# A change to a kernel

A Trainium2 kernel in raw Bass. Each change is traced through the code before it is run; then its result is given, and at the end why.

## The inputs

From the reference program:

~~~python
kernel_name = 'mk_conv_attn_hybrid_d2_conv_nhwc256_r4_e3a4cd'
~~~

The reference program's inputs, by name, type and shape:

~~~text
x: float32 [8, 56, 56, 64]
L0_conv_W1: float32 [32, 64, 4]
L0_conv_B1: float32 [32, 4]
L0_conv_G1: float32 [32, 4]
L0_conv_Be1: float32 [32, 4]
L0_conv_M1: float32 [32, 4]
L0_conv_V1: float32 [32, 4]
L0_conv_W2: float32 [32, 3, 3, 4, 4]
L0_conv_B2: float32 [32, 4]
L0_conv_G2: float32 [32, 4]
L0_conv_Be2: float32 [32, 4]
L0_conv_M2: float32 [32, 4]
L0_conv_V2: float32 [32, 4]
L0_conv_W3: float32 [32, 4, 64]
L0_conv_B3: float32 [32, 64]
L0_conv_G3: float32 [32, 64]
L0_conv_Be3: float32 [32, 64]
L0_conv_M3: float32 [32, 64]
L0_conv_V3: float32 [32, 64]
L1_attn_W_qkv: float32 [192, 64]
L1_attn_W_proj: float32 [64, 64]
L1_attn_b_proj: float32 [64]
L1_attn_temperature: float32 [1]
L1_ffn_W_gat: float32 [64, 16]
L1_ffn_att_src: float32 [4, 4]
L1_ffn_att_dst: float32 [4, 4]
L1_ffn_b_gat: float32 [16]
L1_ffn_ln_gamma: float32 [16]
L1_ffn_ln_beta: float32 [16]
L1_ffn_W1: float32 [4, 64, 128]
L1_ffn_b1: float32 [4, 128]
L1_ffn_W2: float32 [4, 128, 64]
L1_ffn_b2: float32 [4, 64]
L1_ffn_edge_index: int32 [2, 262144]
~~~

## The kernel

This version passes the check below. Parts that the changes do not touch are left out, as marked.

~~~python
from contextlib import ExitStack
import numpy as np
import concourse.bass as bass
from concourse import mybir
F32 = mybir.dt.float32
BF16 = mybir.dt.bfloat16
I32 = mybir.dt.int32
ALU = mybir.AluOpType
ACT = mybir.ActivationFunctionType
AX = mybir.AxisListType
N, H, W, C = 8, 56, 56, 64
PATHS, DP = 32, 4
CHUNKS = PATHS * C // 128
ROWS = 8
TILES = H // ROWS
PIX = ROWS * W
SUB = 4
TOK = PIX // SUB
TOKENS = N * H * W
# ... lines 20 to 31 left out
PH, PW = H + 2 * HALO, W + 2 * HALO
def ahead(n, t, k):
    return n + (t + k) // TILES, (t + k) % TILES
def wait(eng, semaphore, value):
    if not isinstance(value, int) or value > 0:
        eng.wait_ge(semaphore, value)
class Link:
    def __init__(self, eng, semaphore):
        self.eng, self.semaphore, self.n = eng, semaphore, 0
# ... lines 41 to 44 left out
class Strip:
    def __init__(self, turn, par):
        self.turn, self.par, self.i = turn, par, turn * 2 + par
# ... lines 48 to 69 left out
EDGES = 262144
EF = EDGES // 128
LOW = EF // 128
# ... lines 73 to 84 left out
MISS = float(1 << 20)
HIDE = 1.0e30
FC = 128
NFC = EF // FC
HOT = 8
AHEAD = 4
STATE = 2 * GHEADS + GH
ZT = 512
STACK = 9 * 2 * DP
REST_AT, LAST_PART_AT = 0, 3
SORT_SLOTS = (4, 5, 6, 7, 8, 9, 10, 11, 12)
TAPS_AT = (4, 5, 6, 7, 8, 9, 10, 11, 12)
FOLD_AT, TURN_AT, PROJECT_AT = 0, 2, 13
SORT_FIRST = 44
def clear(nc, semaphores):
    with nc.Block() as block:
        @block.gpsimd
        def _(pool):
# ... lines 103 to 112 stand in the diff
        self.plan.append(("negate", 4, 2, 4))
        for k in range(1, all_bits + 1):
            if k > col_bits:
                self.plan.append(("turn", 0))
                self.plan += [("compare", LOW << (j - col_bits)) for j in range(k - 1, col_bits - 1, -1)]
                self.plan.append(("turn", 1))
            self.plan += [("compare", 1 << j) for j in range(min(k, col_bits) - 1, -1, -1)]
            if k < col_bits - 1:
                self.plan.append(("negate", 4 << k, 1 << k, 3 << k))
            elif k == col_bits - 1:
                self.plan += [("negate", EF, EF // 2, EF), ("sign", 0)]
            elif k < all_bits:
                self.plan.append(("sign", k - col_bits + 1))
# ... lines 126 to 138 stand in the diff
                v = x[:].rearrange("p (n q) -> p n q", q=size)[:, :, a:b]
                dve.tensor_scalar(v, v, -1.0, None, ALU.mult).then_inc(self.stepped, 1)
            elif kind == "sign":
                dve.tensor_scalar(x[:], x[:], self.psign[:, args[0]:args[0] + 1], None, ALU.mult).then_inc(self.stepped, 1)
            else:
                src = x[:].rearrange("p (n two d) -> p n two d", two=2, d=args[0])
                dst = y[:].rearrange("p (n two d) -> p n two d", two=2, d=args[0])
                if half == 0:
# ... lines 147 to 186 stand in the diff
        semaphores = []
        def sem(name):
            semaphores.append(ctx.enter_context(nc.semaphore(name)))
            return semaphores[-1]
        ident = sb("c_ident", [128, 128])
        pathmask = sb("c_pathmask", [128, PATHS])
        fold = sb("c_fold", [128, C])
        w1 = sb("c_w1", [C, 128])
        w2c = sb("c_w2c", [128, 9, DP])
        w2 = sb("c_w2", [128, 9, 128])
        w3c = sb("c_w3c", [128, C])
        pair = sb("c_pair", [128, 2])
        w3m = sb("c_w3m", [128, 2, C]); w3r = sb("c_w3r", [128, 2, C])
        w3p = sb("c_w3p", [128, 3, 2 * C], BF16)
        w3 = sb("c_w3", [STACK, CHUNKS, 2 * C], BF16)
        bn1 = sb("c_bn1", [128, 5])
        bn2 = sb("c_bn2", [128, 5])
        bn3 = sb("c_bn3", [128, 5, CHUNKS])
# ... lines 205 to 211 left out
        wqkv = sb("c_wqkv", [C, 3 * C])
        qscale = sb("c_qscale", [128, 1])
        zero = sb("c_zero", [C, PH * PW // 2])
        x_tok = sb("x_tok", [TOK, TILES, SUB, C])
        x_ch = sb("x_ch", [C, TILES, PIX])
        h1 = sb("h1", [128, H + 2, W + 2])
        h2 = sb("h2", [128, 3, PIX])
        h2r = sb("h2r", [128, PIX])
        h2p = sb("h2p", [128, 3, 3, PIX], BF16)
        stack = [sb(f"stack{k}", [STACK, CHUNKS, PIX], BF16) for k in range(3)]
        acc = sb("acc", [128, 3, PIX])
        usum = sb("usum", [TOK, SUB, C])
        t1 = sb("t1", [TOK, TILES, SUB, C])
        cen = sb("cen", [TOK, SUB, C])
        sq = sb("sq", [TOK, SUB, C])
        z = sb("z", [TOK, TILES, SUB, C])
        stat = sb("stat", [TOK, TILES, 6, SUB])
        z_ch = sb("z_ch", [C, TILES, PIX])
# ... lines 230 to 244 stand in the diff
        prep = sem("prep")
        prep_sqrt = sem("prep_sqrt")
        weights = sem("weights")
        a1_ready = sem("a1_ready"); h1_done = sem("h1_done")
        c_ready = sem("c_ready"); h2_done = sem("h2_done")
        e_ready = sem("e_ready"); stt_done = sem("stt_done")
        f_ready = sem("f_ready"); u_done = sem("u_done"); t1_done = sem("t1_done")
        ln_step = sem("ln_step"); var_done = sem("var_done"); std_done = sem("std_done"); z_done = sem("z_done")
        zt_ready = sem("zt_ready"); zt_done = sem("zt_done")
        qkv_ready = sem("qkv_ready"); qk_done = sem("qk_done"); v_done = sem("v_done")
        t1_stored = [sem(f"t1_stored{t}") for t in range(TILES)]
        qkv_stored = [sem(f"qkv_stored{t}") for t in range(TILES)]
        zero_set = sem("zero_set"); pad_stored = sem("pad_stored")
        x_view = io["x"].rearrange("n (t s r) w c -> n t (r w) s c", t=TILES, s=SUB)
        t1_view = t1_dram.rearrange("(n t s p) c -> n t p s c", n=N, t=TILES, s=SUB)
        xc_view = io["x_ch"].rearrange("c n (t q) -> n t c q", t=TILES)
        N_CONST = 13
        SLOT = (0, 1, 0, 1, 0, 1, 2)
        assert len(SLOT) == TILES
        stacked = [sem(f"stacked{t}") for t in range(TILES)]
        parts_out = [sem(f"parts_out{t}") for t in range(TILES)]; w3_out = sem("w3_out")
        parts_dram = nc.dram_tensor("scratch_parts", [3, 128, 3, PIX], BF16, kind="Internal").ap()
        w3_dram = nc.dram_tensor("scratch_w3", [128, 3, 2 * C], BF16, kind="Internal").ap()
        w3_in = sem("w3_in"); part_done = [sem(f"part_done{k}") for k in range(2)]; rest_done = sem("rest_done"); split_done = sem("split_done")
        by_chunk = lambda a: a.rearrange("(c k) x -> k c x", c=CHUNKS)
        HC = 2 * DP
        with nc.Block() as block:
            @block.sync
            def _(sp):
                loads = [(ident[:], io["ident"]), (pathmask[:], io["pathmask"]), (fold[:], io["fold"]),
# ... lines 275 to 282 left out
                for dst, src in loads:
                    sp.dma_start(dst, src).then_inc(const_in, 16)
                assert len(loads) == N_CONST
                for t in range(TILES):
                    load_x(0, t)
                for k, a in enumerate((sort_key, sort_other)):
                    sp.dma_start(a[:].bitcast(I32), io["edges"][k].rearrange("(p f) -> p f", p=128)).then_inc(edges_in, 16)
                sp.dma_start(signs[:], io["psign"]).then_inc(edges_in, 16)
                sp.wait_ge(zero_set, 1)
                for n in range(N):
                    for pad in (kpad_dram[:, n].rearrange("c y x -> c (y x)"),
                                vpad_dram[n].rearrange("y x c -> (y x c)").rearrange("(p q) -> p q", p=C)):
                        for half in range(2):
                            size = PH * PW // 2
                            sp.dma_start(pad[:, half * size:(half + 1) * size], zero[:]).then_inc(pad_stored, 16)
                sp.wait_ge(pad_stored, 64 * N)
                def stores(n, t):
                    g = n * TILES + t
                    sp.wait_ge(t1_done, g + 1)
                    sp.dma_start(t1_view[n, t], t1[:, t]).then_inc(t1_stored[t], 16)
                    sp.wait_ge(qk_done, g + 1)
                    y0 = HALO + ROWS * t
                    sp.dma_start(q_dram[:, n, PIX * t:PIX * (t + 1)], qk[0:C, t]).then_inc(qkv_stored[t], 16)
                    sp.dma_start(kpad_dram[:, n, y0:y0 + ROWS, HALO:HALO + W],
                                 qk[C:2 * C, t].rearrange("c (y x) -> c y x", x=W)).then_inc(qkv_stored[t], 16)
                    sp.wait_ge(v_done, g + 1)
                    for r in range(2):
                        sp.dma_start(vpad_dram[n, y0 + r:y0 + ROWS:2, HALO:HALO + W, :].rearrange("s x c -> x s c"),
                                     v[r * W:(r + 1) * W, t]).then_inc(qkv_stored[t], 16)
                def image(n, last):
                    for t in range(TILES):
                        if not last:
                            sp.wait_ge(u_done, n * TILES + t + 1)
                            load_x(n + 1, t)
                        stores(n, t)
                with sp.Fori(0, N - 1) as n:
                    image(n, False)
                image(N - 1, True)
                sp.wait_ge(stepped, sort.steps)
                sp.dma_start(sorted_dram, sort.result[:]).then_inc(sorted_out, 16)
                sp.wait_ge(sorted_out, 16)
                for t in range(TILES):
                    sp.wait_ge(t1_stored[t], 16 * N)
                    sp.wait_ge(qkv_stored[t], 64 * N)
            @block.gpsimd
# ... lines 328 to 334 stand in the diff
                pe.wait_ge(weights, 1)
                pe.wait_ge(prep_sqrt, 4)
                pe.wait_ge(zero_set, 2)
                pe.wait_ge(w3_in, 16 * 9)
                def reduce_1x1(n, t):
                    g = n * TILES + t
                    pe.wait_ge(x_loaded[t], 32 * (n + 1))
                    wait(pe, h1_done, g)
                    pe.matmul(psH1[:, 0:PIX], w1[:], x_ch[:, t], start=True, stop=True).then_inc(a1_ready, 1)
                def conv3(n, t):
                    g = n * TILES + t
                    def one(tap):
                        if tap == 0:
                            pe.wait_ge(h1_done, g + (2 if t < TILES - 1 else 1))
                            wait(pe, h2_done, g)
                        dy, dx = divmod(tap, 3)
                        m = pe.matmul(psH2[:, 0:PIX].rearrange("p (y x) -> p y x", x=W), w2[:, tap, :],
                                      h1[:, ROWS * t + dy:ROWS * (t + 1) + dy, dx:dx + W],
                                      start=(tap == 0), stop=(tap == 8))
                        if tap == 8:
                            m.then_inc(c_ready, 1)
                    return [lambda tap=tap: one(tap) for tap in range(9)]
                def expand(n, t, taps, others):
                    g = n * TILES + t
                    pe.wait_ge(stacked[t], 16 * 9 * (n + 1))
                    for c in range(CHUNKS):
                        wait(pe, stt_done, g * CHUNKS + c - 1)
                        pe.matmul(psE[c % 2][:, 0:PIX], w3[:, c, :], stack[SLOT[t]][:, c, :],
# ... lines 363 to 368 stand in the diff
                        taps.pop(0)()
                def to_tokens(n, t):
# ... lines 371 to 376 stand in the diff
                    m.then_inc(f_ready, 1)
                def z_to_channels(n, t):
                    g = n * TILES + t
                    pe.wait_ge(z_done, g + 1)
                    wait(pe, zt_done, g)
                    pe.sem_inc(passed, 1)
                    for s in range(SUB):
                        m = pe.transpose(psT[0:C, s * TOK:(s + 1) * TOK], z[:, t, s, :], ident[0:TOK, 0:TOK])
                    m.then_inc(zt_ready, 1)
                def project(n, t):
                    g = n * TILES + t
                    pe.wait_ge(zt_done, g + 1)
# ... lines 389 to 394 stand in the diff
                    m.then_inc(qkv_ready, 1)
                def image(n, first, last):
                    for t in range(TILES):
                        if not (last and t + 3 >= TILES):
                            reduce_1x1(*ahead(n, t, 3))
                        others = {}
                        if not (first and t == 0):
                            others[FOLD_AT] = lambda at=ahead(n, t, -1): to_tokens(*at)
                        if not (first and t <= 1):
                            others[TURN_AT] = lambda at=ahead(n, t, -2): z_to_channels(*at)
                            others[PROJECT_AT] = lambda at=ahead(n, t, -2): project(*at)
                        expand(n, t, [] if last and t + 2 >= TILES else conv3(*ahead(n, t, 2)), others)
                for t in range(3):
                    reduce_1x1(0, t)
# ... lines 409 to 418 stand in the diff
                    project(N - 1, t)
            @block.scalar
            def _(act):
                for k, (dst, src) in enumerate([(s1[:, 0:1], bn1[:, 4:5]), (s2[:, 0:1], bn2[:, 4:5]), (s3[:], bn3[:, 4, :]), (s3e[:], bn3e[:, 1, :])]):
                    act.wait_ge(prep, 1)
                    act.activation(dst, src, ACT.Sqrt).then_inc(prep_sqrt, 1)
                act.wait_ge(weights, 1)
                act.wait_ge(zero_set, 2)
                act.dma_start(w3_dram, w3p[:]).then_inc(w3_out, 16)
                act.wait_ge(w3_out, 16)
                for j in range(3):
                    for i in range(3):
                        at = (3 * j + i) * HC
                        act.dma_start(w3[at:at + HC], by_chunk(w3_dram[:, j])).then_inc(w3_in, 16)
                def h1_relu(n, t):
                    g = n * TILES + t
                    act.wait_ge(a1_ready, g + 1)
                    act.activation(h1[:, ROWS * t + 1:ROWS * (t + 1) + 1, 1:W + 1],
# ... lines 437 to 449 left out
                def stack_parts(n, t):
                    act.wait_ge(parts_out[t], 16 * (n + 1))
                    for j in range(3):
                        for i in range(3):
                            at = (3 * j + i) * HC
                            act.dma_start(stack[SLOT[t]][at:at + HC], by_chunk(parts_dram[SLOT[t], :, i])).then_inc(stacked[t], 16)
                def relu(n, t, first):
                    if not first:
                        act.wait_ge(t1_stored[t], 16 * n)
                    act.wait_ge(u_done, n * TILES + t + 1)
                    act.activation(t1[:, t], usum[:], ACT.Relu).then_inc(t1_done, 1)
# ... lines 461 to 464 left out
                def turned(n, t):
                    act.wait_ge(zt_ready, n * TILES + t + 1)
                    act.activation(z_ch[:, t], psT[0:C, 0:PIX], ACT.Copy).then_inc(zt_done, 1)
                def qkv(n, t, first):
# ... lines 469 to 479 left out
                    act.activation(v[:, t], psV[0:TOK, 0:SUB * C].rearrange("p (s c) -> p s c", c=C), ACT.Copy).then_inc(v_done, 1)
                def image(n, first, last):
                    for t in range(TILES):
                        if not (last and t + 3 >= TILES):
                            h1_relu(*ahead(n, t, 3))
                        if not (last and t + 1 >= TILES):
                            second_part(*ahead(n, t, 1))
                            store_parts(*ahead(n, t, 1))
                        if not (first and t == 0):
                            relu(*ahead(n, t, -1), first)
                        if not (first and t <= 1):
                            turned(*ahead(n, t, -2))
                        if not (last and t + 1 >= TILES):
                            stack_parts(*ahead(n, t, 1))
                        if not (first and t <= 1):
                            qkv(*ahead(n, t, -2), first)
                        if not (last and t + 2 >= TILES):
                            h2_relu(*ahead(n, t, 2))
                        if not (first and t == 0):
                            layernorm(*ahead(n, t, -1))
# ... lines 500 to 506 left out
                image(0, True, False)
                with act.Fori(1, N - 1) as n:
                    image(n, False, False)
                image(N - 1, False, True)
                turned(N - 1, TILES - 2)
                relu(N - 1, TILES - 1, False)
                qkv(N - 1, TILES - 2, False)
                layernorm(N - 1, TILES - 1)
                turned(N - 1, TILES - 1)
                qkv(N - 1, TILES - 1, False)
            @block.vector
            def _(dve):
# ... lines 519 to 556 left out
                LN_STEPS = 6
                def layernorm_ops(n, t):
                    g = n * TILES + t
                    at = lambda k: g * LN_STEPS + base + k
                    st = lambda j: stat[:, t, j]
                    bc = lambda j: stat[:, t, j].unsqueeze(2).to_broadcast([TOK, SUB, C])
                    def residual():
                        dve.wait_ge(f_ready, g + 1)
                        dve.tensor_tensor(usum[:], psF[0:TOK, 0:SUB * C].rearrange("p (s c) -> p s c", c=C),
                                          x_tok[:, t], ALU.add).then_inc(u_done, 1)
                    def total():
                        dve.wait_ge(t1_done, g + 1)
                        dve.tensor_reduce(st(0), t1[:, t], AX.X, ALU.add).then_inc(ln_step, 1)
                    def minus_mean():
                        dve.wait_ge(ln_step, at(1))
                        dve.tensor_scalar(st(1), st(0), -1.0 / C, None, ALU.mult).then_inc(ln_step, 1)
                    def center():
                        dve.wait_ge(ln_step, at(2))
                        dve.tensor_tensor(cen[:], t1[:, t], bc(1), ALU.add).then_inc(ln_step, 1)
                    def square():
                        dve.wait_ge(ln_step, at(3))
                        dve.tensor_tensor(sq[:], cen[:], cen[:], ALU.mult).then_inc(ln_step, 1)
                    def squares():
                        dve.wait_ge(ln_step, at(4))
                        dve.tensor_reduce(st(2), sq[:], AX.X, ALU.add).then_inc(ln_step, 1)
                    def variance():
                        dve.wait_ge(ln_step, at(5))
                        dve.tensor_scalar(st(3), st(2), 1.0 / C, LN_EPS, ALU.mult, ALU.add).then_inc(var_done, 1)
                    def inverse():
                        dve.wait_ge(std_done, g + 1)
                        dve.reciprocal(st(5), st(4)).then_inc(ln_step, 1)
                    def scale():
                        dve.wait_ge(ln_step, at(6))
                        dve.tensor_tensor(z[:, t], cen[:], bc(5), ALU.mult).then_inc(z_done, 1)
                    return [residual, total, minus_mean, center, square, squares, variance, inverse, scale]
                dve.wait_ge(edges_in, 48)
                dst = sort_other[:].bitcast(I32)
                dve.tensor_scalar(dst, dst, SRC_BITS, 1 << 30, ALU.logical_shift_left, ALU.bitwise_or).then_inc(built, 1)
# ... lines 595 to 608 stand in the diff
                    wait(dve, split_done, g)
                    dve.tensor_tensor(h2r[:], h2[:, SLOT[t]], h2p[:, SLOT[t], 0], ALU.subtract).then_inc(rest_done, 1)
                def last_part(n, t):
                    g = n * TILES + t
                    dve.wait_ge(part_done[1], g + 1)
                    dve.tensor_tensor(h2p[:, SLOT[t], 2], h2r[:], h2p[:, SLOT[t], 1], ALU.subtract).then_inc(split_done, 1)
                def tile(n, t, pending):
                    g = n * TILES + t
                    for c in range(CHUNKS):
                        for k, at in enumerate(SORT_SLOTS):
                            if at == c and g * len(SORT_SLOTS) + k in sort_at:
                                sort_at.pop(g * len(SORT_SLOTS) + k)()
                        if g + 1 < N * TILES:
                            if c == REST_AT:
                                rest(*ahead(n, t, 1))
                            if c == LAST_PART_AT:
                                last_part(*ahead(n, t, 1))
                        dve.wait_ge(e_ready, g * CHUNKS + c + 1)
# ... lines 627 to 633 left out
                        if c % 2 == 0 and c >= 2 or c >= 14:
                            if pending:
                                pending.pop(0)()
                    while pending:
                        pending.pop(0)()
                rest(0, 0)
                last_part(0, 0)
                for n in range(N):
                    for t in range(TILES):
                        tile(n, t, [] if n == 0 and t == 0 else layernorm_ops(*ahead(n, t, -1)))
                for op in layernorm_ops(N - 1, TILES - 1):
                    op()
                for at in sorted(sort_at):
                    sort_at[at]()
        clear(nc, semaphores)
def attention_phase(nc, io, t1_dram, q_dram, kpad_dram, vpad_dram, t2_dram):
    with ExitStack() as ctx:
        sb = lambda name, shape, dt=F32: ctx.enter_context(nc.sbuf_tensor(name, shape, dt))
        sb2 = lambda name, shape: [sb(f"{name}{i}", shape) for i in range(2)]
        ps = lambda name, shape: ctx.enter_context(nc.psum_tensor(name, shape, F32))
        semaphores = []
        def sem(name):
            semaphores.append(ctx.enter_context(nc.semaphore(name)))
            return semaphores[-1]
        ident = sb("a_ident", [128, 128])
# ... lines 659 to 665 left out
        t1 = sb2("t1", [TOK, 2, C])
# ... lines 667 to 675 left out
        psS = [ps(f"psS{i}", [128, 512]) for i in range(3)]
        psP = [ps(f"psP{i}", [128, 512]) for i in range(2)]
        psO = [ps(f"psO{i}", [128, 512]) for i in range(2)]
        psM = ps("psM", [128, 512])
# ... lines 680 to 692 left out
        t1_view = t1_dram.rearrange("(i r p) c -> i p r c", r=2, p=TOK)
        t2_view = t2_dram.rearrange("(i r p) c -> i p r c", r=2, p=TOK)
        consts = [(ident[:], "ident"), (headmask[0:C], "headmask"), (headmask[C:2 * C], "headmask"), (wproj[:], "wproj")]
        N_CONST = len(consts) + 1 + 2
        PAIRS = N * STRIPS // 2
        def windows(n, y):
            row = vpad_dram[n, bass.ds(y, 1)]
            return bass.AP(row.tensor, row.offset, [[C, WIN], [QCOLS * C, BLOCKS], [1, C]])
        def every_strip(eng, step):
            step(Strip(0, 0), True, False)
            step(Strip(0, 1), False, False)
            with eng.Fori(1, PAIRS - 1) as turn:
# ... lines 705 to 708 left out
        with nc.Block() as block:
            @block.sync
            def _(sp):
                for dst, name in consts:
                    sp.dma_start(dst, io[name]).then_inc(const_in, 16)
# ... lines 714 to 716 left out
                def loads(n, s, par, i):
                    wait(sp, s_ready, 3 * i - 3)
                    sp.dma_start(keys[par][0:C, :],
                                 kpad_dram[:, n, bass.ds(s * QROWS, WIN), :].rearrange("c y x -> c (y x)")).then_inc(kq_loaded[par], 16)
                    sp.dma_start(keys[par][C:KROWS, :], io["kfeat"][bass.ds(s, 1)].rearrange("o f x -> (o f) x")).then_inc(kq_loaded[par], 16)
                    wait(sp, exp_q, i - 1)
                    sp.dma_start(q[par][:], q_dram[:, n, bass.ds(s * SPIX, SPIX)]).then_inc(kq_loaded[par], 16)
                    wait(sp, pv_ready, 4 * i - 4)
# ... lines 725 to 729 left out
                with sp.Fori(1, STRIPS // 2) as pair:
                    for par in range(2):
                        loads(0, pair * 2 + par, par, pair * 2 + par)
                with sp.Fori(1, N) as n:
                    with sp.Fori(0, STRIPS // 2) as pair:
# ... lines 735 to 737 left out
            def _(pool):
# ... lines 739 to 741 left out
                def spread_q(st):
                    i, par = st.i, st.par
                    pool.wait_ge(kq_loaded[par], 48 * (st.turn + 1))
                    wait(pool, s_ready, 3 * i - 3)
# ... lines 746 to 749 left out
                def add_bias(st):
                    i, par = st.i, st.par
                    pool.wait_ge(t2a_done, i + 1)
                    wait(pool, t2_stored[par], 16 * (st.turn))
# ... lines 754 to 769 left out
            def _(pe):
                pe.wait_ge(const_in, 16 * N_CONST)
                def scores(st):
# ... lines 773 to 775 left out
                    for bank, (a, b) in enumerate(BANKS):
                        wait(pe, sub_done, 3 * i - 3 + bank + 1)
                        for blk in range(a, b):
                            x = blk * QCOLS
                            m = pe.matmul(psS[bank][:, (blk - a) * KEYS:(blk - a + 1) * KEYS],
# ... lines 781 to 784 left out
                def turn_probs(st):
                    i, par = st.i, st.par
                    for k, (a, b) in enumerate(GROUPS):
                        pe.wait_ge(exp_done, 3 * i + (1, 2, 3, 3)[k])
                        wait(pe, pt_done, 4 * i + k - 1)
                        for blk in range(a, b):
                            m = pe.transpose(psP[k % 2][0:KEYS, (blk - a) * 128:(blk - a + 1) * 128],
                                             prob[par][:, blk * KEYS:(blk + 1) * KEYS], ident[:])
                        m.then_inc(pt_ready, 1)
                def weigh_values(st):
                    i, par = st.i, st.par
                    pe.wait_ge(v_loaded[par], 16 * WIN * (st.turn + 1))
                    for k, (a, b) in enumerate(GROUPS):
                        pe.wait_ge(pt_done, 4 * i + k + 1)
                        wait(pe, own_done, 4 * i + k - 1)
# ... lines 800 to 803 left out
                def project(st):
                    i, par = st.i, st.par
                    pe.wait_ge(o_done, i + 1)
                    wait(pe, t2a_done, i)
# ... lines 808 to 822 left out
            def _(act):
                def exponentials(st):
                    i, par = st.i, st.par
                    for bank, (a, b) in enumerate(BANKS):
                        act.wait_ge(sub_done, 3 * i + bank + 1)
                        p = prob[par][:, a * KEYS:b * KEYS]
                        act.activation(p, p, ACT.Exp).then_inc(exp_done, 1)
                def copy_probs(st):
                    i, par = st.i, st.par
                    for k, (a, b) in enumerate(GROUPS):
                        act.wait_ge(pt_ready, 4 * i + k + 1)
                        if k == 0:
                            wait(act, pv_ready, 4 * i)
                        act.activation(prob_t[:, a:b, :], psP[k % 2][0:KEYS, 0:(b - a) * 128].rearrange("k (b m) -> k b m", m=128),
                                       ACT.Copy).then_inc(pt_done, 1)
                def load_t1(st):
                    i, par = st.i, st.par
                    wait(act, t2a_done, i - 1)
                    act.dma_start(t1[par][:], t1_view[i]).then_inc(t1_loaded[par], 16)
# ... lines 842 to 849 left out
            def _(dve):
                dve.wait_ge(const_in, 16 * N_CONST)
                def subtract_max(st):
                    i, par = st.i, st.par
                    for bank, (a, b) in enumerate(BANKS):
                        dve.wait_ge(s_ready, 3 * i + bank + 1)
                        s = psS[bank][:, 0:(b - a) * KEYS].rearrange("p (b k) -> p b k", k=KEYS)
                        dve.tensor_reduce(mx[par][:, a:b], s, AX.X, ALU.max).then_inc(mx_done, 1)
                        dve.wait_ge(mx_done, 3 * i + bank + 1)
# ... lines 859 to 861 left out
                def own_head(st):
                    i, par = st.i, st.par
                    for k, (a, b) in enumerate(GROUPS):
# ... lines 865 to 875 left out
                    wait(dve, pr_ready, i - 1)
# ... lines 877 to 879 left out
                def residual(st):
# ... lines 881 to 883 left out
                    wait(dve, t2_done, i - 1)
                    dve.tensor_tensor(t2a[par][:], psM[0:TOK, SPIX:SPIX + 2 * C].rearrange("p (r c) -> p r c", c=C), t1[par][:],
# ... lines 886 to 896 left out
def index_phase(nc, io, key_dram, digit_dram, edge_dram, first_dram, ends_dram):
    with ExitStack() as ctx:
        sb = lambda name, shape, dt=F32: ctx.enter_context(nc.sbuf_tensor(name, shape, dt))
        sem = lambda name: ctx.enter_context(nc.semaphore(name))
        key = sb("i_key", [128, EF], I32)
        dst = sb("i_dst", [128, EF], I32)
        part_i = sb("i_part", [128, EF], I32)
        dstf = sb("i_dstf", [128, EF])
# ... lines 905 to 909 left out
        with nc.Block() as block:
            @block.sync
            def _(sp):
                sp.dma_start(key[:].bitcast(F32), key_dram).then_inc(const_in, 16)
# ... lines 914 to 921 left out
            def _(dve):
                done = Link(dve, step)
                dve.wait_ge(const_in, 16)
                done(dve.tensor_scalar(dst[:], key[:], SRC_BITS, NODES - 1, ALU.logical_shift_right, ALU.bitwise_and))
                done(dve.tensor_scalar(part_i[:], dst[:], 127, None, ALU.bitwise_and))
                dve.tensor_copy(dstf[:], dst[:])
                done(dve.tensor_copy(out[:, :, 4, :], chunks(part_i)))
                done(dve.tensor_scalar(part_i[:], dst[:], 7, None, ALU.logical_shift_right))
                dve.tensor_copy(first[:], dst[:, 0:1])
                dve.tensor_copy(ends[:, 0:1], dstf[:, 0:1])
                dve.tensor_copy(ends[:, 1:2], dstf[:, EF - 1:EF])
                dve.tensor_copy(out[:, :, 5, :], chunks(part_i)).then_inc(digits, 1)
                dve.tensor_scalar(out[:, :, 0, :].bitcast(I32), chunks(key), (1 << SRC_BITS) - 1, None, ALU.bitwise_and)
# ... lines 935 to 941 left out
def table_phase(nc, io, t2_dram, z_dram, table_dram, adst_dram):
    with ExitStack() as ctx:
        sb = lambda name, shape, dt=F32: ctx.enter_context(nc.sbuf_tensor(name, shape, dt))
        sb2 = lambda name, shape: [sb(f"{name}{i}", shape) for i in range(2)]
        ps = lambda name, shape: ctx.enter_context(nc.psum_tensor(name, shape, F32))
        sem = lambda name: ctx.enter_context(nc.semaphore(name))
        ident = sb("t_ident", [128, 128])
# ... lines 949 to 959 left out
        psZ = [ps(f"t_psZ{i}", [128, 512]) for i in range(4)]
        psR = [ps(f"t_psR{i}", [128, 512]) for i in range(2)]
# ... lines 962 to 966 left out
        step = sem("step"); cen_done = sem("cen_done"); sq_done = sem("sq_done"); var_done = sem("var_done")
# ... lines 968 to 974 left out
        def every_chunk(eng, step_of):
            with eng.Fori(0, NCH // 2) as turn:
                for par in range(2):
                    step_of(turn, par)
        with nc.Block() as block:
            @block.sync
            def _(sp):
                sp.dma_start(ident[:], io["ident"]).then_inc(const_in, 16)
                sp.dma_start(wg[:, 0:GH], io["wgat"]).then_inc(const_in, 16)
                for k, name in enumerate(("att_src", "att_dst")):
# ... lines 985 to 994 left out
                with sp.Fori(0, NCH // 2 - 1) as turn:
# ... lines 996 to 1004 left out
            def _(dve):
# ... lines 1006 to 1032 left out
            def _(pool):
# ... lines 1034 to 1042 left out
            def _(pe):
                pe.wait_ge(weights, 2)
                def rows_of(turn, par):
# ... lines 1046 to 1048 left out
                    for h, (a, b) in enumerate(PARTS):
                        for j in range(a, b):
                            m = pe.transpose(psZ[par * 2 + h][0:C, (j - a) * 128:(j - a + 1) * 128], z[par][:, j, :], ident[:])
# ... lines 1052 to 1060 left out
            def _(act):
                def copies(turn, par):
# ... lines 1063 to 1066 left out
                    for h, (a, b) in enumerate(PARTS):
# ... lines 1068 to 1074 left out
def edge_phase(nc, io, z_dram, table_dram, adst_dram, digit_dram, edge_dram, node_dram, first_dram, b_dram, state_dram, y_dram):
    with ExitStack() as ctx:
        sb = lambda name, shape, dt=F32: ctx.enter_context(nc.sbuf_tensor(name, shape, dt))
        sb2 = lambda name, shape, dt=F32: [sb(f"{name}{i}", shape, dt) for i in range(2)]
        sem = lambda name: ctx.enter_context(nc.semaphore(name))
# ... lines 1080 to 1127 left out
        with nc.Block() as block:
            @block.sync
            def _(sp):
# ... lines 1131 to 1143 left out
                with sp.Fori(0, NFC // 2 - 1) as turn:
# ... lines 1145 to 1162 left out
                with sp.Fori(0, NFC // AHEAD - 1) as turn:
# ... lines 1164 to 1170 left out
            def _(pool):
# ... lines 1172 to 1193 left out
                with pool.Fori(1, NFC // AHEAD) as turn:
# ... lines 1195 to 1197 left out
            def _(dve):
# ... lines 1199 to 1204 left out
                with dve.Fori(0, NFC // 2) as turn:
# ... lines 1206 to 1275 left out
                with dve.Fori(0, NFC // AHEAD) as turn:
# ... lines 1277 to 1282 left out
            def _(act):
# ... lines 1284 to 1305 left out
                with act.Fori(0, NFC // 2 - 1) as turn:
# ... lines 1307 to 1312 left out
            def _(pe):
                pe.wait_ge(zeroed_hot, 1)
                pe.matmul(psC, zero[:], zero[:], start=True, stop=False).then_inc(hot_used, 1)
                with pe.Fori(0, NFC // 2) as turn:
# ... lines 1317 to 1339 left out
                with pe.Fori(0, NFC // 2) as turn:
# ... lines 1341 to 1343 left out
def join_phase(nc, io, state_dram, node_dram, first_dram, ends_dram, sums_dram):
    with ExitStack() as ctx:
        sb = lambda name, shape, dt=F32: ctx.enter_context(nc.sbuf_tensor("j_" + name, shape, dt))
        sem = lambda name: ctx.enter_context(nc.semaphore(name))
        ident = sb("ident", [128, 128]); last_pos = sb("last_pos", [128, 1])
# ... lines 1349 to 1365 left out
        const_in = sem("const_in"); ix_in = sem("ix_in"); widened = sem("widened"); turned = sem("turned"); step = sem("step")
# ... lines 1367 to 1371 left out
        with nc.Block() as block:
            @block.sync
            def _(sp):
                sp.dma_start(first_ix[:], first_dram).then_inc(ix_in, 16)
                sp.dma_start(end_ix[:], node_dram[0]).then_inc(ix_in, 16)
                sp.dma_start(tail[:], state_dram.rearrange("(p x) c -> p x c", p=128)[:, EF - 1, :]).then_inc(const_in, 16)
                for a, b in ((ends, ends_dram), (ident, io["ident"]), (last_pos, io["last_pos"])):
# ... lines 1379 to 1385 left out
            def _(pool):
# ... lines 1387 to 1403 left out
            def _(dve):
# ... lines 1405 to 1423 left out
                dve.wait_ge(turned, 1)
# ... lines 1425 to 1458 left out
            def _(pe):
                pe.wait_ge(const_in, 64)
                pe.wait_ge(widened, 1)
                for k in range(5):
                    m = pe.transpose(psT[:, k, :], wide[:, k, :], ident[:])
                m.then_inc(turned, 1)
                pe.wait_ge(carried, 1)
                for k in range(3):
                    m = pe.transpose(psC[:, k, :], carry_t[:, k, :], ident[0:GH, 0:GH])
                m.then_inc(turned_back, 1)
            @block.scalar
            def _(act):
# ... lines 1471 to 1474 left out
def output_phase(nc, io, table_dram, adst_dram, sums_dram, y_dram, t2_dram, out_dram):
    with ExitStack() as ctx:
        sb = lambda name, shape, dt=F32: ctx.enter_context(nc.sbuf_tensor("g_" + name, shape, dt))
        sem = lambda name: ctx.enter_context(nc.semaphore(name))
# ... lines 1479 to 1510 left out
        with nc.Block() as block:
            @block.sync
            def _(sp):
# ... lines 1514 to 1516 left out
                for k, name in enumerate(("b_gat", "ln_gamma", "ln_beta")):
# ... lines 1518 to 1526 left out
                with sp.Fori(0, NCH // SLOTS - 1) as turn:
# ... lines 1528 to 1535 left out
            def _(dve):
# ... lines 1537 to 1581 left out
                with dve.Fori(0, NCH // SLOTS) as turn:
# ... lines 1583 to 1593 left out
            def _(pool):
# ... lines 1595 to 1600 left out
                with pool.Fori(0, NCH // SLOTS) as turn:
# ... lines 1602 to 1609 left out
            def _(act):
# ... lines 1611 to 1616 left out
def host_layout(inputs):
# ... lines 1618 to 1622 left out
    out = {
        "x": f(x),
        "x_ch": f(x.reshape(N, H * W, C).transpose(2, 0, 1)),
# ... lines 1626 to 1633 left out
        "ident": np.eye(128, dtype=np.float32),
# ... lines 1635 to 1639 left out
    out["headmask"] = np.kron(np.eye(HEADS), np.ones((HD, 1))).astype(np.float32)
    out["wproj"] = f(g("L1_attn_W_proj").T)
    out["bproj"] = f(g("L1_attn_b_proj"))
    ffn = lambda name: g("L1_ffn_" + name)
    out["wgat"], out["att_src"], out["att_dst"] = f(ffn("W_gat")), f(ffn("att_src")), f(ffn("att_dst"))
    for name in ("b_gat", "ln_gamma", "ln_beta"):
        out[name] = f(ffn(name))
    out["ffn_w1"] = f(ffn("W1").transpose(1, 0, 2))
    out["ffn_b1"] = f(ffn("b1").T)
    out["ffn_w2"] = f(ffn("W2").transpose(1, 0, 2))
    out["ffn_b2"] = f(ffn("b2").reshape(1, EXPERTS * C))
    out["edges"] = f(ffn("edge_index"))
    out["psign"] = partition_signs()
    out["before"] = np.triu(np.ones((128, 128)), 1).astype(np.float32)
    out["iota"] = np.tile(np.arange(128), (128, 1)).astype(np.float32)
    out["last_pos"] = (np.arange(128)[:, None] * EF + EF - 1).astype(np.float32)
    return out
def build_program(nc, io, out):
# ... lines 1658 to 1670 stand in the diff
    edge_phase(nc, io, z, table, adst, digit, edge, node, first, b, state, y)
    join_phase(nc, io, state, node, first, ends, sums)
    output_phase(nc, io, table, adst, sums, y, t2, out)
def kernel(**inputs):
    from concourse import bacc
    from concourse.bass_utils import run_bass_kernel_spmd
    nc = bacc.Bacc("TRN2", target_bir_lowering=False, num_devices=1)
    arrays, io = {}, {}
    for name, a in host_layout(inputs).items():
        arrays["in_" + name] = a
        io[name] = nc.dram_tensor("in_" + name, a.shape, mybir.dt.from_np(a.dtype), kind="ExternalInput").ap()
    out = nc.dram_tensor("out", [N, H, W, C], F32, kind="ExternalOutput").ap()
    build_program(nc, io, out)
    result = run_bass_kernel_spmd(nc, [arrays], core_ids=[0])
    return result.results[0]["out"]
~~~

## The check

Each version is built for the chip and then run in the instruction-level simulator with its race detector on. The run must end, and the outputs must be finite and agree with the reference within bounds. A version can fail by a data race, a semaphore race, a deadlock, NaN or inf, wrong values, a read of memory that it has not written, or a refusal by the build. The simulator fills memory that was never written with NaN and refuses most reads of bytes that still belong to an earlier tile.

## Change 1, to the kernel above

~~~diff
--- before.py
+++ after.py
@@ -103,10 +103,10 @@
             for s in semaphores:
                 pool.sem_clear(s)
 class Sort:
-    HALVES = 4
-    def __init__(self, key, other, psign, key_dram, turned_dram, stepped, moved):
-        self.buffers, self.psign, self.drams = [key, other], psign, [key_dram, turned_dram]
-        self.stepped, self.moved = stepped, moved
+    ROUNDS = 4
+    def __init__(self, key, other, psign, stepped, turn_ready, turn_done):
+        self.buffers, self.psign = [key, other], psign
+        self.stepped, self.turn_ready, self.turn_done = stepped, turn_ready, turn_done
         self.plan = []
         col_bits = EF.bit_length() - 1
         all_bits = col_bits + 7
@@ -126,13 +126,13 @@
         self.flips = sum(step[0] in ("compare", "turn") for step in self.plan)
         self.result = self.buffers[self.flips % 2]
         self.steps = sum(step[0] != "turn" for step in self.plan)
-    def vector_steps(self, dve):
-        now, steps, moves = 0, 0, 0
-        turned, out = False, []
-        def one(kind, args, now, steps, moves, half):
+    def vector_steps(self, dve, bank):
+        now, steps, turns = 0, 0, 0
+        out = []
+        def one(kind, args, now, steps, turns, half):
             if half == 0:
                 wait(dve, self.stepped, steps)
-                wait(dve, self.moved, moves)
+                wait(dve, self.turn_done, turns * self.ROUNDS)
             x, y = self.buffers[now], self.buffers[1 - now]
             if kind == "negate":
                 size, a, b = args
@@ -147,40 +147,39 @@
                     dve.tensor_tensor(dst[:, :, 0, :], src[:, :, 0, :], src[:, :, 1, :], ALU.min)
                 else:
                     dve.tensor_tensor(dst[:, :, 1, :], src[:, :, 0, :], src[:, :, 1, :], ALU.max).then_inc(self.stepped, 1)
+        def copy_back(now, turns, r):
+            dve.wait_ge(self.turn_ready, turns * self.ROUNDS + r + 1)
+            size = LOW // self.ROUNDS
+            dve.tensor_copy(self.buffers[1 - now][:].rearrange("h (p l) -> h l p", l=LOW)[:, r * size:(r + 1) * size, :],
+                            bank[:].rearrange("h (l p) -> h l p", p=128)).then_inc(self.turn_done, 1)
         for kind, *args in self.plan:
             if kind == "turn":
-                moves += 16 * (1 + self.HALVES)
+                for r in range(self.ROUNDS):
+                    out.append((lambda a=(now, turns, r): copy_back(*a), (now, steps, turns, r)))
+                turns += 1
                 now = 1 - now
-                turned = True
                 continue
             for half in range(2 if kind == "compare" else 1):
-                out.append((lambda a=(kind, args, now, steps, moves, half): one(*a), turned))
-                turned = False
+                out.append((lambda a=(kind, args, now, steps, turns, half): one(*a), None))
             steps += 1
             if kind == "compare":
                 now = 1 - now
         return out
-    def turns(self, pool):
-        now, steps, moves = 0, 0, 0
-        size = 128 // self.HALVES
-        for kind, *args in self.plan:
-            if kind == "turn":
-                dram = self.drams[args[0]]
-                pool.wait_ge(self.stepped, steps)
-                pool.dma_start(dram, self.buffers[now][:]).then_inc(self.moved, 16)
-                moves += 16
-                pool.wait_ge(self.moved, moves)
-                src = dram.rearrange("p (h l) -> h p l", l=LOW)
-                dst = self.buffers[1 - now][:].rearrange("h (p l) -> h p l", l=LOW)
-                for k in range(self.HALVES):
-                    pool.dma_start(dst[:, k * size:(k + 1) * size], src[:, k * size:(k + 1) * size]).then_inc(self.moved, 16)
-                moves += 16 * self.HALVES
-                now = 1 - now
-                continue
-            steps += 1
-            if kind == "compare":
-                now = 1 - now
-def conv_phase(nc, io, t1_dram, q_dram, kpad_dram, vpad_dram, key_dram, turned_dram, sorted_dram):
+    def schedule(self, marks):
+        slot, at = 0, {}
+        for k, mark in enumerate(marks):
+            slot += 1 if mark is None else 2
+            at[slot] = k
+        return at
+    def turn(self, pe, bank, ident, now, steps, turns, r):
+        pe.wait_ge(self.stepped, steps)
+        wait(pe, self.turn_done, turns * self.ROUNDS + r)
+        size = LOW // self.ROUNDS
+        src = self.buffers[now][:].rearrange("p (h l) -> p l h", l=LOW)
+        for j in range(size):
+            m = pe.transpose(bank[:, j * 128:(j + 1) * 128], src[:, r * size + j, :], ident[:])
+        m.then_inc(self.turn_ready, 1)
+def conv_phase(nc, io, t1_dram, q_dram, kpad_dram, vpad_dram, sorted_dram):
     with ExitStack() as ctx:
         sb = lambda name, shape, dt=F32: ctx.enter_context(nc.sbuf_tensor(name, shape, dt))
         ps = lambda name, shape: ctx.enter_context(nc.psum_tensor(name, shape, F32))
@@ -230,15 +229,23 @@
         qk = sb("qk", [128, TILES, PIX])
         v = sb("v", [TOK, TILES, SUB, C])
         sort_key = sb("sort_key", [128, EF]); sort_other = sb("sort_other", [128, EF]); signs = sb("signs", [128, 8])
-        edges_in = sem("edges_in"); built = sem("built"); stepped = sem("stepped"); moved = sem("moved"); sorted_out = sem("sorted_out")
-        sort = Sort(sort_key, sort_other, signs, key_dram, turned_dram, stepped, moved)
+        edges_in = sem("edges_in"); built = sem("built"); stepped = sem("stepped"); sorted_out = sem("sorted_out")
+        turn_ready = sem("turn_ready"); turn_done = sem("turn_done")
+        sort = Sort(sort_key, sort_other, signs, stepped, turn_ready, turn_done)
+        marks = [mark for _, mark in sort.vector_steps(None, None)][SORT_FIRST:]
+        sort_slots = sort.schedule(marks)
+        turn_at = {}
+        for slot, k in sort_slots.items():
+            if marks[k] is not None:
+                turn_at[slot // len(SORT_SLOTS), SORT_SLOTS[slot % len(SORT_SLOTS)] - 1] = marks[k]
         psT = ps("psT", [128, 512])
         psH1 = ps("psH1", [128, 512])
         psH2 = ps("psH2", [128, 512])
         psE = [ps(f"psE{i}", [128, 512]) for i in range(2)]
-        psF = ps("psF", [128, 512])
+        psTurn = ps("psTurn", [128, 512])
         psQK = ps("psQK", [128, 512])
-        psV = ps("psV", [128, 512])
+        psFV = ps("psFV", [128, 512])
+        psF, psV = psFV[:, 0:SUB * C], psFV[:, SUB * C:2 * SUB * C]
         passed = sem("passed")
         const_in = sem("const_in")
         x_loaded = [sem(f"x_loaded{t}") for t in range(TILES)]
@@ -328,7 +335,6 @@
             def _(pool):
                 pool.memset(zero[:], 0.0).then_inc(zero_set, 1)
                 pool.memset(h1[:], 0.0).then_inc(zero_set, 1)
-                sort.turns(pool)
             @block.tensor
             def _(pe):
                 pe.wait_ge(const_in, 16 * N_CONST)
@@ -363,6 +369,8 @@
                                   start=True, stop=True).then_inc(e_ready, 1)
                         if c in TAPS_AT and taps:
                             taps.pop(0)()
+                        if (g, c) in turn_at:
+                            sort.turn(pe, psTurn, ident, *turn_at.pop((g, c)))
                         if c in others:
                             others[c]()
                     while taps:
@@ -371,6 +379,7 @@
                     g = n * TILES + t
                     pe.wait_ge(stt_done, (g + 1) * CHUNKS)
                     wait(pe, u_done, g)
+                    wait(pe, v_done, g - 1)
                     for s in range(SUB):
                         m = pe.matmul(psF[0:TOK, s * C:(s + 1) * C], acc[:, SLOT[t], s * TOK:(s + 1) * TOK], fold[:],
                                       start=True, stop=True)
@@ -389,6 +398,7 @@
                     wait(pe, qk_done, g)
                     pe.matmul(psQK[:, 0:PIX], wqkv[:, 0:128], z_ch[:, t], start=True, stop=True).then_inc(qkv_ready, 1)
                     wait(pe, v_done, g)
+                    pe.wait_ge(u_done, min(g + 2, N * TILES))
                     for s in range(SUB):
                         m = pe.matmul(psV[0:TOK, s * C:(s + 1) * C], z_ch[:, t, s * TOK:(s + 1) * TOK], wqkv[:, 128:192],
                                       start=True, stop=True)
@@ -409,10 +419,9 @@
                 for t in range(2):
                     for tap in conv3(0, t):
                         tap()
-                image(0, True, False)
-                with pe.Fori(1, N - 1) as n:
-                    image(n, False, False)
-                image(N - 1, False, True)
+                for n in range(N):
+                    image(n, n == 0, n == N - 1)
+                assert not turn_at
                 to_tokens(N - 1, TILES - 1)
                 for t in range(TILES - 2, TILES):
                     z_to_channels(N - 1, t)
@@ -595,14 +604,10 @@
                 dve.wait_ge(built, 1)
                 dve.tensor_tensor(sort_key[:].bitcast(I32), dst, sort_key[:].bitcast(I32), ALU.bitwise_or).then_inc(built, 1)
                 dve.wait_ge(built, 2)
-                sort_at = {}
-                slot = 0
-                steps = sort.vector_steps(dve)
-                for step, _ in steps[:SORT_FIRST]:
+                steps = [step for step, _ in sort.vector_steps(dve, psTurn)]
+                for step in steps[:SORT_FIRST]:
                     step()
-                for step, turned in steps[SORT_FIRST:]:
-                    slot += len(SORT_SLOTS) if turned else 1
-                    sort_at[slot] = step
+                sort_at = {slot: steps[SORT_FIRST + k] for slot, k in sort_slots.items()}
                 def rest(n, t):
                     g = n * TILES + t
                     dve.wait_ge(part_done[0], g + 1)
@@ -1658,13 +1663,13 @@
     dram = lambda name, shape, dt=F32: nc.dram_tensor("scratch_" + name, shape, dt, kind="Internal").ap()
     t1 = dram("t1", [TOKENS, C]); t2 = dram("t2", [TOKENS, C])
     q = dram("q", [C, N, H * W]); kpad = dram("kpad", [C, N, PH, PW]); vpad = dram("vpad", [N, PH, PW, C])
-    key = dram("key", [128, EF]); turned = dram("turned", [128, EF]); ordered = dram("ordered", [128, EF])
+    ordered = dram("ordered", [128, EF])
     z = dram("z", [C, TOKENS]); table = dram("table", [TOKENS, ROW]); adst = dram("adst", [TOKENS, GHEADS])
     digit = dram("digit", [NFC, 128, 2, FC]); edge = dram("edge", [NFC, 128, 4, FC]); node = dram("node", [2, 128, 128], I32)
     first = dram("first", [128, 1], I32); ends = dram("ends", [128, 2])
     b = dram("b", [EDGES, GHEADS]); state = dram("state", [EDGES, STATE]); sums = dram("sums", [TOKENS, STATE])
     y = dram("y", [TOKENS, EXPERTS * C])
-    conv_phase(nc, io, t1, q, kpad, vpad, key, turned, ordered)
+    conv_phase(nc, io, t1, q, kpad, vpad, ordered)
     attention_phase(nc, io, t1, q, kpad, vpad, t2)
     index_phase(nc, io, ordered, digit, edge, first, ends)
     table_phase(nc, io, t2, z, table, adst)
~~~

### Trace

1. The diff, hunk by hunk.
 - `Sort.__init__`: `HALVES`, the DRAM scratch and `moved` go; `ROUNDS = 4`, `turn_ready` and `turn_done` arrive.
 - `vector_steps`: takes `bank`, waits on `turn_done`, and emits four `copy_back` entries per turn with a mark.
 - `turns` on the Pool queue is removed; `schedule` and the PE method `turn` are added.
 - `conv_phase`: `sort_slots` and `turn_at` are computed; `psTurn` takes a bank; `psF` and `psV` become halves of `psFV`.
 - PE: `expand` calls `sort.turn`; `to_tokens` gains a `v_done` wait; `project` gains a `u_done` wait; the image loop is unrolled.
 - DVE: `sort_at` is built from `sort_slots`.
 - `build_program`: the `key` and `turned` scratch go.

2. PSUM space. The banks are psT, psH1, psH2, psE×2, psTurn, psQK and psFV, which make 8 of 8. In `psFV`, F covers columns 0–255 and V covers 256–511. One turn round writes `size = LOW // ROUNDS` = 16/4 = 4 blocks of 128 columns, 512 fp32, exactly one bank.

3. Is the turn the same permutation as before? Formerly `src = dram "p (h l) -> h p l"` went into `buffers "h (p l)"`, so new[h,p,l] = old[p,h,l]. Now `src[:, r * size + j, :]` is [p, h] at stride 16. Its transpose lands at bank[h, j*128+p], and the copy goes to "h l p" at l = r*4+j. This gives new[h,p,l] = old[p,h,l], for both turn directions. The out, in and identity operands are all fp32. The Trainium skill's PSUM page says transposes write the input dtype uncast. Keys have bit 30 set and a dst field below 25088, so with a 15-bit source field they are finite normal floats; the value of `SRC_BITS` itself is in a left-out line.

4. Does the first turn fall inside the 44 steps issued before the tiles? EF = 2048 gives `col_bits` 11 and `all_bits` 18. Turns begin at k = 12, after 66 compares, which are 132 entries. The first 44 hold no mark, so every copy_back has its PE partner in `turn_at`.

5. Do the slots fit? There are 171 compares, giving 342 entries, plus 1 + 9 + 2 + 7 = 19 negates and signs: 361 unmarked. Marks number 7×2×4 = 56. After the first 44, 317 + 2×56 = 429 slots remain, below 56×9 = 504. The last slot is in tile 47, so `assert not turn_at` holds if `(g, c)` are Python ints. The unrolled `for n in range(N)` makes g an int.

6. Position of a round. Slot s sits on the DVE at c = SORT_SLOTS[s%9], before that c's `e_ready` wait; the PE has it at c−1, between 3 and 11, after E matmul c−1. Marked slots lie two after their predecessor. Can the PE wait for something the DVE cannot reach? Take a copy at c = 8: the PE turns at c = 7. It waits on `stepped` (round 0) or `turn_done >= turns*4+r` (later rounds), met by the DVE entry at c = 6. That entry precedes the `e_ready` wait for c = 6, which the PE has already issued. Crossing a tile, slot%9 = 0 puts the PE at c = 3, its predecessor at c = 11 of the preceding tile. The DVE's copy then waits on `turn_ready`, given by the PE at c−1, whose E matmul needs stt only through c−3. No cycle forms.

7. Order of accesses to the sort buffers. `pe.wait_ge(self.stepped, steps)` covers all earlier vector steps, including the un-incremented min half, which is waited through the max half behind it on the strict-FIFO DVE queue. The copy writes `buffers[1 - now]`, last read by an earlier step counted in `stepped`; the chain stepped → PE → `turn_ready` orders it. The next vector step waits `turns * ROUNDS`, with `turns` already incremented: first turn 4, last turn 56. It may overwrite the old buffer only after round 3's copy, which waited for the last transposes. The PE's four transposes per round complete in program order, so the increment on the last one covers all four.

8. Reuse of `psTurn`: round r of turn q waits `turn_done >= 4q + r`, meaning that every prior copy is complete. The first round has value 0 and `wait` skips it. The copy waits 4q + r + 1. Only the DVE increments `turn_done`, and only the PE increments `turn_ready`.

9. The shared `psFV` bank is the sharp place: PE writes, DVE reads of F and ACT reads of V must never overlap, since the PSUM page makes even read against read on one bank an error. At tile G the PE runs to_tokens(G−1) at c = 0 and project(G−2) at c = 13.
 - to_tokens(G−1) waits `u_done >= G-1` (residual of G−2 read) and `v_done >= G-2` (V of G−3 evacuated, the newest V written).
 - project(G−2) waits `v_done >= G-2` and `u_done >= G`: the residual of G−1, the newest F, has been read.
 So F write, F read, V write and V read alternate strictly. DVE and ACT reads are ordered through these waits.

10. First trips: to_tokens(0) at G = 1 needs nothing; to_tokens(1) has v wait 0; project(0) waits `min(2, 56)`. Middle, G = 20: to_tokens(19) waits v 18; project(18) waits u 20. End: to_tokens(55) waits v 54, meaning V of 53, projected in tile 55. project(54) and project(55) both wait `min(g+2, 56)` = 56, the final residual, and `v_done` 54 and 55 separate the two V writes.

11. Do those new waits deadlock? At tile G, project at c = 13 needs residual(G−1), popped on the DVE after c = 2, itself needing only f_ready from c = 0. In to_tokens(G), `v_done` G−1 needs ACT's qkv(G−2), which follows relu(G−1), turned(G−2) and stack_parts(G+1); none needs PE work from tile G+1. In the tail, residual(55) follows to_tokens(55), which precedes project(54); ACT's relu(55) stands before qkv(54), and both become ready. The left-out qkv waits were not altered.

12. `start=True` clears written-bits over the whole bank, F and V together. Each is a complete single matmul with `start=True, stop=True`, so no partial sum can be lost.

13. Removed pieces. The Pool turns took with them waits on `stepped` and `moved`; both uses are replaced above. The drams `key` and `turned` have no remaining printed reader; `index_phase` takes `ordered`. `SP` still waits `stepped` at `sort.steps`, and the plan ends in compares, so `sort.result` is complete. `vector_steps(None, None)` only builds lambdas. `copy_back` runs on VectorE with one PSUM input and an SBUF output, which is legal.

14. Weighing: no fault was found. The riskiest access is the shared `psFV` bank, closed by `pe.wait_ge(u_done, min(g + 2, N * TILES))` together with `wait(pe, v_done, g - 1)`. The residual doubt lies in left-out lines and the exactness of the fp32 key transpose. The forecast is a pass.

Verdict before the run: it passes the check (chance of passing: 86 in 100).

### Result

The version passed the check. It also gave the right result on a Trainium2 chip.

## Why change 1 passed

A near version failed with a data race:

~~~text
PsumBankConflict: PSUM bank conflict (core 0): PE WRITE(psFV) and the earlier Activation READ(psFV) both use PSUM bank 7, partitions 0-31, and nothing orders them: the earlier instruction is Activation instruction #80 and engine PE is only synchronized with Activation instructions through #67.
Prior Instruction I-4757 : ACT Activation wait:S[qkv_ready]>=2 out=[dt.float32@v_set:[[1792, 112], [1, 256]]] in=[dt.float32@psFV_set+256:[[512, 112], [1, 256]], 0, 1, 0] func=ActivationFunctionType.Copy  update:S[v_done]++1
[cut]
~~~

From that version to this one:

~~~diff
--- before.py
+++ after.py
@@ -380,4 +380,5 @@
                     pe.wait_ge(stt_done, (g + 1) * CHUNKS)
                     wait(pe, u_done, g)
+                    wait(pe, v_done, g - 1)
                     for s in range(SUB):
                         m = pe.matmul(psF[0:TOK, s * C:(s + 1) * C], acc[:, SLOT[t], s * TOK:(s + 1) * TOK], fold[:],
@@ -398,4 +399,5 @@
                     pe.matmul(psQK[:, 0:PIX], wqkv[:, 0:128], z_ch[:, t], start=True, stop=True).then_inc(qkv_ready, 1)
                     wait(pe, v_done, g)
+                    pe.wait_ge(u_done, min(g + 2, N * TILES))
                     for s in range(SUB):
                         m = pe.matmul(psV[0:TOK, s * C:(s + 1) * C], z_ch[:, t, s * TOK:(s + 1) * TOK], wqkv[:, 128:192],
~~~

The fragile place is `psFV`: F in columns 0–255 and V in 256–511 share one bank. PE writes both halves, the Vector engine reads F and the Scalar engine reads V. The deciding rule comes from the PSUM skill page: two engines may not touch one bank × quadrant at the same time, even at disjoint columns. The message applies it.

The near version lacked both added waits. Its message gives the reader as the Activation copy from `psFV_set+256` with `qkv_ready>=2`, the V evacuation of tile 0. The PE write is not identified by instruction. It is likely `to_tokens(2)`, since `project(1)` already had `wait(pe, v_done, g)` with g = 1. At tile 3, `to_tokens(2)` comes after `project(0)` on the PE queue, and only `wait(pe, u_done, g)` bore on the bank, which says nothing about ACT's read.

`wait(pe, v_done, g - 1)` makes it wait for `v_done >= 1`, so the copy is over. The second wait, `pe.wait_ge(u_done, min(g + 2, N * TILES))`, keeps `project(G-2)` from writing V until the residual of G−1 has read F. No run of a version lacking only that wait is shown here. Together they make F write, F read, V write and V read alternate.

The trace in hindsight. The forecast was right. Step 9 decided it, with the counts of step 10: `to_tokens(2)` needs `v_done >= 1`, and `project(0)` needs `u_done >= 2`. The recount gives 361 unmarked entries, 56 marks, last slot 429 in tile 47, and no pending turn. Step 3 left the value of `SRC_BITS` open, and step 11 rested on left-out qkv waits; the simulator pass settles both for these inputs, and the chip run also gave the right result.

To carry over. When two PSUM tensors read by different engines are merged into one bank, check that each PE write to either half waits for the latest read of the other half, not only of its own.
